# A change to a kernel

A Trainium2 kernel in raw Bass. Each change is traced through the code before it is run; then its result is given, and at the end why.

## The inputs

The reference program's inputs, by name, type and shape:

~~~text
x: float32 [100000, 128]
src: int32 [50000]
dst: int32 [50000]
edge_weight: float32 [50000]
L0_gnn_W1l: float32 [256, 128]
L0_gnn_b1l: float32 [256]
L0_gnn_W1r: float32 [256, 128]
L0_gnn_W2l: float32 [128, 256]
L0_gnn_b2l: float32 [128]
L0_gnn_W2r: float32 [128, 256]
L1_gnn_W1: float32 [128, 64]
L1_gnn_b1: float32 [64]
L1_gnn_W2: float32 [64, 128]
L1_gnn_b2: float32 [128]
L1_gnn_gamma: float32 [128]
L1_gnn_beta: float32 [128]
L2_gnn_bases: float32 [8, 128, 128]
L2_gnn_comp: float32 [1, 8]
L2_gnn_root: float32 [128, 128]
L2_gnn_bias: float32 [128]
L3_gnn_W1: float32 [128, 128]
L3_gnn_b1: float32 [128]
L3_gnn_W2: float32 [128, 128]
L3_gnn_b2: float32 [128]
~~~

## The kernel

This version passes the check below. Parts that the changes do not touch are left out, as marked.

~~~python
import concourse.bass as bass
from concourse import mybir
from contextlib import ExitStack
P = 128
D = 128
HID = 256
# ... lines 7 to 13 stand in the diff
ALPHA = 0.2
REC = 4
# ... lines 16 to 20 left out
AX = mybir.AxisListType
def slot(group, ring):
    return group[1] % ring
def turn(group, ring):
    t, k = group
    return t * (RING // ring) + k // ring
def number(group):
    return group[0] * RING + group[1]
def before(group):
    return (group[1] - 2) % RING, group[0] + (group[1] - 2) // RING + 1
def static(group):
    return isinstance(group[0], int)
def very_first(group):
    return static(group) and number(group) == 0
def ahead(group, n):
    return (group[0], group[1] + n)
class Shape:
    def __init__(self, nodes, edges):
        self.nodes, self.edges = nodes, edges
        self.groups = -(-nodes // (GROUP * RING)) * RING
        self.tail_group = nodes // GROUP
        self.tail = nodes - self.tail_group * GROUP
        self.padded = self.groups * GROUP
        self.per_part = -(-(edges + 1 + MAX_MAIN * P + OVER * P) // P)
# ... lines 45 to 56 stand in the diff
    assert s.edge_parts <= P and P * s.per_part >= s.edges + (MAX_MAIN + OVER) * P and s.tail % BLK == 0
    records = nc.dram_tensor("edge_records", [P * s.per_part + s.edges + OVER * P, REC], I32).ap()
# ... lines 59 to 64 left out
        def sb(name, shape, dt=F32):
            return ctx.enter_context(nc.sbuf_tensor(name, shape, dt))
        k = {}
        k["table"] = sb("group_table", [1, s.table * REC], I32)
        k["base"] = sb("group_base", [P, s.table])
        k["iota"] = sb("node_of_column", [P, GROUP])
        k["ident"] = sb("identity", [P, P])
        k["eps"] = sb("eps", [P, 1])
# ... lines 73 to 85 left out
        k["bias"] = sb("bias_s", [P, D])
# ... lines 87 to 92 left out
        for kind, x_of, rows, to, projected in (
                ("sage1", x, x, y_dram, p_dram), ("sage2", y_dram, p_dram, x1_dram, None),
                ("contrast", x1_dram, x1_dram, x2_dram, None), ("basis", x2_dram, x2_dram, x3_dram, None),
                ("weighted", x3_dram, x3_dram, out, None)):
# ... lines 97 to 102 left out
        def sb(name, shape, dt=F32):
            return ctx.enter_context(nc.sbuf_tensor(name, shape, dt))
# ... lines 105 to 133 left out
        cleared = sem("cleared")
# ... lines 135 to 246 left out
def node_pass(nc, s, k, kind, span, records, x_dram, rows_dram, out_dram, p_dram):
    base_group, end_group, MAIN = span
# ... lines 249 to 254 stand in the diff
    weighted = kind == "weighted"
    final = kind == "weighted"
    cols = MAIN + BLK
    width = D + 2 if degree else D
    with ExitStack() as ctx:
        def sb(name, shape, dt=F32):
            return ctx.enter_context(nc.sbuf_tensor(f"{kind}{base_group}_{name}", shape, dt))
        def pb(name, cols):
            return ctx.enter_context(nc.psum_tensor(f"{kind}{base_group}_{name}", [P, cols], F32))
# ... lines 264 to 271 left out
        xin = sb("xin", [P, RING, BLK, D])
        msg = sb("msg", [P, 2, MAIN, D])
        hi = sb("msg_hi", [P, 2, MAIN, width], F32R)
        lo = sb("msg_lo", [P, 2, MAIN, D], F32R)
# ... lines 276 to 287 stand in the diff
        meta_o = sb("ometa", [P, OVER, REC], I32)
        raw_o = sb("oraw", [P, OVER, D])
        msg_o = sb("omsg", [P, OVER, D])
        hi_o = sb("omsg_hi", [P, OVER, width], F32R)
        lo_o = sb("omsg_lo", [P, OVER, D], F32R)
        rel_o = sb("orel_dst", [P, OVER])
        S_o = sb("oonehot", [P, OVER, GROUP], F32R)
        st_o = sb("obn", [P, OVER, 6])
        mv_o = sb("omean_var", [P, OVER, 2])
        std_o = sb("ostd", [P, OVER])
        rstd_o = sb("orstd", [P, OVER])
        nb_o = sb("oneg_mean_rstd", [P, OVER])
        if degree:
            deg = sb("deg", [P, BLK])
            invg = sb("inv_deg", [P, BLK])
# ... lines 303 to 305 left out
            HT = sb("hiddenT", [P, 2, GROUP])
            p_s = sb("p_tile", [P, 2, BLK, D])
            agg = pb("agg", 1024)
            tr = pb("transposed", 1024)
            hid = pb("hidden", 1024)
# ... lines 311 to 334 stand in the diff
            tr = pb("transposed", 512)
            hid = pb("hidden", 512)
            outp = pb("out", 512)
        if kind == "basis":
            aT = sb("aggT", [P, GROUP])
            hT = sb("hT", [P, GROUP])
            tr = pb("transposed", 512)
            outp = pb("out", 512)
        if kind == "weighted":
            zT = sb("zT", [P, GROUP])
            gT = sb("hiddenT", [P, GROUP])
            hid = pb("hidden", 512)
            outp = pb("out", 512)
        meta_in = sems("meta_in", RING)
        x_in = sems("x_in", RING)
        raw_in = [sems(f"raw_in{c}_", RING) for c in range(MAIN)]
        seg = sems("onehot_built", RING)
        stats = sem("stats")
        moments = sem("moments")
        std_ready = sem("std")
        rstd_ready = sem("rstd")
        coef = sem("coef")
        relset = sem("rel")
        rows_ready = sems("rows_ready", RING)
        lo_ready = sems("lo_ready", RING)
        h_ready = sems("h_ready", RING)
# ... lines 361 to 363 left out
        out_ready = sems("out_ready", 2)
        stored = sems("stored", 2)
        cleared = sem("cleared")
        zeroed = sem("zeroed")
        tick = sem("tick")
# ... lines 369 to 372 left out
        o_moments = sem("omoments")
        o_std = sem("ostd")
        o_rstd = sem("orstd")
        o_coef = sem("ocoef")
# ... lines 377 to 388 left out
            p_stored = sems("p_stored", 2)
        dense = {n: sem(n) for n in {
# ... lines 391 to 404 stand in the diff
            return number(group) + base_group
        def done(count):
            return max(count, 0) if isinstance(count, int) else count
        def quads(eng, step, last=None):
# ... lines 409 to 419 left out
        final_group = (GROUPS // RING - 1, RING - 1)
# ... lines 421 to 423 left out
        def rounds_of(eng, group, body):
            most = -(-s.edges // (OVER * P))
            n = table(eng, group, 1, most)
            with eng.If(n > 0):
                before = table(eng, group, 2, most * s.table)
                with eng.Fori(0, n) as i:
                    body(i, before + i)
# ... lines 431 to 433 left out
        def _(sp):
            def load_meta(group):
                r, u = slot(group, RING), turn(group, RING)
                for c in range(MAIN):
                    sp.wait_ge(raw_in[c][r], u * 16)
                sp.wait_ge(seg[r], u)
                if weighted:
                    sp.wait_ge(lo_ready[r], u)
                    sp.wait_ge(rows_ready[r], u)
                first = table(sp, group, 0, s.edges)
                sp.dma_start(meta[:, r, :, :].rearrange("p c w -> p (c w)"),
                             records[bass.ds(first, MAIN * P), :].rearrange("(p c) w -> p (c w)", c=MAIN)
                             ).then_inc(meta_in[r], 16)
            def load_x(group, where, parts=P):
                r, u = slot(group, RING), turn(group, RING)
                if normed:
                    sp.wait_ge(xb_ready[r], u)
                    sp.wait_ge(h_ready[r], u)
                else:
                    sp.wait_ge(out_ready[slot(group, 2)], done(turn(group, 2) - 1))
                sp.dma_start(xin[0:parts, r, :, :].rearrange("p b f -> p (b f)"), rows_of(x_dram, where, parts * BLK)
                             ).then_inc(x_in[r], 16)
            def x_or_tail(group):
                g = node_group(group)
                if g < s.tail_group or (x_dram.shape[0] > s.nodes and g < s.groups):
                    load_x(group, g)
                elif g == s.tail_group and s.tail:
                    load_x(group, g, s.tail // BLK)
                else:
                    load_x(group, 0)
            def overflow(group):
                most = -(-s.edges // (OVER * P))
                n = table(sp, group, 1, most)
                with sp.If(n > 0):
                    first = table(sp, group, 0, s.edges)
                    before = table(sp, group, 2, s.table * most)
                    with sp.Fori(0, n) as i:
                        o = before + i
                        sp.wait_ge(o_rows, o + 1)
                        sp.wait_ge(o_seg, o + 1)
                        if weighted:
                            sp.wait_ge(o_lo, o + 1)
                        at = first + MAIN * P + i * (OVER * P)
                        sp.dma_start(meta_o[:, :, :].rearrange("p c w -> p (c w)"),
                                     records[bass.ds(at, OVER * P), :].rearrange("(p c) w -> p (c w)", c=OVER)
                                     ).then_inc(meta_o_in, 16)
            def store(group, parts=P):
# ... lines 481 to 484 left out
                sp.wait_ge(out_ready[q], turn(group, 2) + 1)
                sp.dma_start(rows_of(out_dram, g, parts * BLK), o_s[0:parts, q, :, :].rearrange("p b f -> p (b f)")
                             ).then_inc(stored[q], 16)
            def store_if(group):
                if static(group) and number(group) < 0:
                    return
                if static(group) and final and node_group(group) >= s.tail_group:
                    if node_group(group) == s.tail_group and s.tail:
                        store(group, s.tail // BLK)
# ... lines 494 to 512 stand in the diff
            full = GROUPS if not final else min(GROUPS, s.tail_group + (s.tail > 0) - base_group)
            for q in range(2):
                n = (full + 1 - q) // 2
                sp.wait_ge(stored[q], 16 * n)
# ... lines 517 to 526 stand in the diff
            pool.memset(zero_s[:, :], 0.0).then_inc(zeroed, 1)
            pool.memset(tick_s[:, 0:1], 0.0).then_inc(tick, 1)
            pool.memset(tick_s[:, 1:2], 0.0).then_inc(o_tick, 1)
            pool.wait_ge(zeroed, 1)
            if degree:
                for pad in (hi[:, :, :, D:D + 2], hi_o[:, :, D:D + 2]):
                    one = pad.bitcast(F32)
                    pool.memset(one[..., 0:1], 1.0)
                    pool.memset(one[..., 1:2], 0.0).then_inc(cleared, 1)
# ... lines 536 to 541 stand in the diff
            def gather(group):
                r, u = slot(group, RING), turn(group, RING)
                pool.wait_ge(meta_in[r], (u + 1) * 16)
                pool.wait_ge(rows_ready[r], u)
# ... lines 546 to 552 stand in the diff
                                            ).then_inc(raw_in[c][r], 16)
# ... lines 554 to 562 stand in the diff
                pool.wait_ge(o_rows, o + 1)
                if not normed:
                    pool.wait_ge(o_lo, o + 1)
                pool.wait_ge(o_tick, o + 1)
                pool.tensor_tensor(tick_s[:, 1:2], zero_s[:, :], zero_s[:, :], ALU.add).then_inc(o_tick, 1)
                for j in range(OVER):
# ... lines 569 to 574 stand in the diff
                pool.wait_ge(out_ready[slot(p, 2)], turn(p, 2) + 1)
                pool.tensor_tensor(ng_s[:, :, :], n_s[:, :, :], k["gamma"][:, :].unsqueeze(1).to_broadcast([P, BLK, D]),
# ... lines 577 to 593 stand in the diff
            def ln_moments(group):
                r, g = slot(group, RING), number(group)
# ... lines 596 to 602 stand in the diff
                last.then_inc(stats, 1)
# ... lines 604 to 620 stand in the diff
                dve.tensor_tensor(rel[:, q, :], mf[:, r, :, 1], k["base"][:, bass.ds(g + base_group, 1)].to_broadcast([P, MAIN]), ALU.subtract
                                  ).then_inc(relset, 1)
# ... lines 623 to 641 left out
            def overflow(group):
# ... lines 643 to 647 left out
                def body(i, o):
                    if normed:
# ... lines 650 to 653 left out
                        dve.wait_ge(o_stats, o + 1)
                        relative_over(o)
# ... lines 656 to 661 stand in the diff
                    dve.wait_ge(o_rel, o + 1)
                    for j in range(OVER):
                        last = dve.tensor_scalar(S_o[:, j, :], k["iota"][:, :], rel_o[:, j:j + 1], None, ALU.is_equal)
                    last.then_inc(o_seg, 1)
# ... lines 666 to 673 stand in the diff
                        for j in range(OVER):
# ... lines 675 to 679 left out
                    dve.tensor_tensor(lo_o[:, :, :], of, hi_o[:, :, 0:D].bitcast(F32), ALU.subtract).then_inc(o_lo, 1)
# ... lines 681 to 686 left out
            def out_sum(group):
                q = slot(group, 2)
                if kind == "contrast":
                    dve.wait_ge(dense["ng_ready"], number(group) + 1)
                    term = ng_s[:, :, :]
                else:
                    dve.wait_ge(dense["out_psum"], number(group) + 1)
# ... lines 694 to 700 stand in the diff
                dve.tensor_copy(hT[:, :], tr[:, 0:GROUP]).then_inc(dense["hT_ready"], 1)
            def degree_mean(group):
                g = number(group)
                dve.wait_ge(agg_done[slot(group, RING)], turn(group, RING) + 1)
# ... lines 705 to 708 left out
                dve.reciprocal(invg[:, :], deg[:, :]).then_inc(dense["inv_done"], 1)
# ... lines 710 to 714 left out
            def inverse_degree(group):
                dve.tensor_copy(invg[:, :], k["inv"][:, bass.ds(node_group(group) * BLK, BLK)]).then_inc(dense["inv_copied"], 1)
                dve.wait_ge(dense["inv_copied"], number(group) + 1)
            def neighbour_difference(group):
                inverse_degree(group)
# ... lines 720 to 760 stand in the diff
                prev = None if very_first(group) else ahead(group, -1)
# ... lines 762 to 771 left out
                if kind == "sage2":
                    prepare(ahead(group, 1))
                    inverse_degree(group)
                    dve.wait_ge(agg_done[r], turn(group, RING) + 1)
# ... lines 776 to 787 stand in the diff
                        enhance(prev)
                    square_sum(group)
# ... lines 790 to 804 stand in the diff
                    if prev:
# ... lines 806 to 812 stand in the diff
            dve.sem_inc(o_lo, 1)
# ... lines 814 to 829 stand in the diff
        @block.scalar
        def _(act):
            def ln_std(group):
# ... lines 833 to 839 stand in the diff
                    ins.then_inc(ready, 1)
# ... lines 841 to 860 left out
            def own(group):
# ... lines 862 to 868 left out
                if kind != "weighted":
                    act.wait_ge(dense["hT_psum"], done(g - KEEP + 1))
                for b in range(BLK):
                    c = MAIN + b
                    last = act.activation(h[:, slot(group, KEEP), b, :], xin[:, r, b, :], ACT.Relu, bias=nb[:, q, c:c + 1], scale=rstd[:, q, c:c + 1])
# ... lines 874 to 882 stand in the diff
                    act.wait_ge(o_lo, o + 1)
# ... lines 884 to 892 left out
            def projection(group):
                q = slot(group, 2)
                act.wait_ge(dense["out_psum"], number(group) + 1)
# ... lines 896 to 918 stand in the diff
                    own(nxt)
# ... lines 920 to 924 left out
                    for m, (psum, ready) in enumerate((("hid_a", "HT_a"), ("hid_b", "HT_b"))):
                        act.wait_ge(d[psum], g + 1)
# ... lines 927 to 932 stand in the diff
                    act.wait_ge(d["hid_psum"], g + 1)
# ... lines 934 to 949 stand in the diff
                if kind == "weighted":
                    ln_std(ahead(group, 2))
                    act.wait_ge(d["hid_psum"], g + 1)
                    act.wait_ge(d["out_psum"], g)
                    act.activation(gT[:, :], hid[:, :], ACT.Relu, bias=k["v1"][:, 0:1]).then_inc(d["gT_ready"], 1)
# ... lines 955 to 973 stand in the diff
                        if degree:
                            at = (b // 2) * 512 + (b % 2) * width
                            one = first and b % 2 == 0
                        else:
                            at = b * D
                            one = first and b == 0
# ... lines 980 to 993 stand in the diff
                    ins = pe.transpose(psum[:, b * P:(b + 1) * P], of[:, b, :], k["ident"][:, :])
                return ins
            def outputs(group):
                g, prev = number(group), ahead(group, -1)
                pe.wait_ge(dense["HT_a"], g + 1)
                pe.wait_ge(dense["HT_b"], g + 1)
                pe.wait_ge(out_ready[slot(prev, 2)], turn(prev, 2) + 1)
                pe.wait_ge(p_ready[slot(prev, 2)], turn(prev, 2) + 1)
                for half in range(2):
                    for b in range(BLK):
                        at = half * GROUP + b * D
                        for m in range(2):
                            ins = pe.matmul(outp[:, at:at + D], HT[:, m, b * P:(b + 1) * P],
                                            k["W2"][:, m, half * D:(half + 1) * D], start=m == 0, stop=m == 1)
                ins.then_inc(dense["out_psum"], 1)
            def step(group):
                g, q, r = number(group), slot(group, 2), slot(group, RING)
                d = dense
                pe.wait_ge(lo_ready[r], turn(group, RING) + 1)
                pe.wait_ge(seg[r], turn(group, RING) + 1)
# ... lines 1014 to 1034 stand in the diff
                    pe.wait_ge(d["gT_ready"], g)
                    pe.matmul(hid[:, :], k["V1"][:, :], zT[:, :], start=True, stop=True).then_inc(d["hid_psum"], 1)
                    pe.wait_ge(d["gT_ready"], g + 1)
                    pe.wait_ge(out_ready[(q + 1) % 2], turn(ahead(group, 1), 2))
                    for b in range(BLK):
                        ins = pe.matmul(outp[:, b * D:(b + 1) * D], gT[:, b * P:(b + 1) * P], k["V2"][:, :], start=True, stop=True)
# ... lines 1041 to 1047 stand in the diff
                pe.wait_ge(h_ready[r], turn(group, RING) + 1)
                pe.wait_ge(d["hT_ready"], g)
                transposes(tr[:, 0:GROUP], h[:, slot(group, KEEP), :, :]).then_inc(d["hT_psum"], 1)
# ... lines 1051 to 1117 left out
~~~

## The check

Each version is built for the chip and then run in the instruction-level simulator with its race detector on. The run must end, and the outputs must be finite and agree with the reference within bounds. A version can fail by a data race, a semaphore race, a deadlock, NaN or inf, wrong values, a read of memory that it has not written, or a refusal by the build. The simulator fills memory that was never written with NaN and refuses most reads of bytes that still belong to an earlier tile.

## Change 1, to the kernel above

~~~diff
--- before.py
+++ after.py
@@ -7,7 +7,8 @@
 HALF = 64
 BLK = 4
 GROUP = P * BLK
-MAX_MAIN = 6
+CHUNKS = (12, 5, 2)
+MAX_MAIN = CHUNKS[0]
 OVER = 8
 RING = 4
 EPS = 1e-5
@@ -45,12 +46,10 @@
         while edges % self.per_part:
             self.per_part += 1
         self.edge_parts = edges // self.per_part
-        self.table = self.groups + RING + 1
-        first, second = RING * (self.groups // 64), RING * (self.groups * 17 // 256)
-        cuts = [c for c in (0, first, second, self.groups) if c == 0 or c >= 2 * RING]
-        cuts = sorted(set(cuts))
-        mains = (2 * MAX_MAIN // 3, MAX_MAIN // 3) if len(cuts) < 4 else (MAX_MAIN, 2 * MAX_MAIN // 3, MAX_MAIN // 3)
-        self.spans = [(a, b, m) for a, b, m in zip(cuts, cuts[1:], mains)]
+        self.table = self.groups + RING + 2
+        cuts = [c for c in (RING * (self.groups // 96), RING * (self.groups * 20 // 256)) if c >= 2 * RING]
+        cuts = [0] + cuts + [self.groups]
+        self.spans = [(a, b, m) for a, b, m in zip(cuts, cuts[1:], CHUNKS[-len(cuts) + 1:])]
 def gnn_kernel(nc, x, src, dst, edge_weight, W1l, b1l, W1r, W2cat, b2l, C1, c1, C2, c2, gamma, beta,
                bases, comp, root, bias, V1, v1, V2, v2, out):
     s = Shape(x.shape[0], src.shape[0])
@@ -249,6 +248,7 @@
     GROUPS = end_group - base_group
     LAG = {"sage1": 1, "sage2": 0, "contrast": 2, "basis": 1, "weighted": 1}[kind]
     KEEP = RING if kind == "contrast" else 2
+    X_AHEAD = 3
     normed = kind != "sage2"
     node_major = kind in ("sage1", "sage2", "contrast")
     degree = kind == "sage1"
@@ -276,12 +276,20 @@
         rel = sb("rel_dst", [P, 2, MAIN])
         S = sb("onehot", [P, 2, MAIN, GROUP], F32R)
         st = sb("bn", [P, cols, 6])
-        mv = sb("mean_var", [P, cols, 2])
+        mv = sb("mean_var", [P, 2, cols, 2])
         std = sb("std", [P, cols])
-        rstd = sb("rstd", [P, 2, cols])
+        if kind == "contrast":
+            powers = cols + 2 * BLK
+            exponents = sb("exponents", [P, powers])
+            exponents_o = sb("oexponents", [P, OVER])
+            pow_x = sb("pow_in", [P, 2, powers])
+            rstd = sb("pow_out", [P, 2, powers])
+            var_o = sb("ovar", [P, OVER])
+        else:
+            rstd = sb("rstd", [P, 2, cols])
         nb = sb("neg_mean_rstd", [P, 2, cols])
         h = sb("h", [P, KEEP, BLK, D])
-        xb = sb("x_plus_bias", [P, KEEP, BLK, D])
+        xb = sb("x_plus_bias", [P, RING, BLK, D])
         o_s = sb("out_tile", [P, 2, BLK, D])
         zero_s = sb("zero", [1, 1])
         tick_s = sb("tick", [1, 2])
@@ -311,24 +319,20 @@
             outp = pb("out", 1024)
             sums = agg[:, :].rearrange("p (k c) -> p k c", k=2)[:, :, 0:2 * width].rearrange("p k (j c) -> p k j c", c=width)
         else:
-            agg = pb("agg", 512)
+            sum_banks = pb("agg", 1024)
         if kind == "sage2":
             invg = sb("inv_deg", [P, BLK])
         if kind == "contrast":
             invg = sb("inv_deg", [P, BLK])
             diff = sb("diff", [P, BLK, D])
             sq = sb("sq", [P, BLK, D])
-            ssq = sb("ssq", [P, BLK])
-            nrm = sb("norm", [P, BLK])
             th = sb("tanh", [P, BLK])
             ta = sb("alpha_tanh", [P, BLK])
             hT = sb("hT", [P, GROUP])
             hc = sb("hiddenT", [HALF + 1, GROUP])
-            e_s = sb("enhanced", [P, BLK, D])
+            e_s = sb("enhanced", [P, 2, BLK, D])
             st2 = sb("bn2", [P, BLK, 6])
             mv2 = sb("mean_var2", [P, BLK, 2])
-            std2 = sb("std2", [P, BLK])
-            rstd2 = sb("rstd2", [P, BLK])
             nb2 = sb("nb2", [P, BLK])
             n_s = sb("normed", [P, BLK, D])
             ng_s = sb("normed_gamma", [P, BLK, D])
@@ -391,14 +395,17 @@
             "sage1": ["deg_max", "inv_done", "mean_ready", "hT_psum", "mT_psum", "hT_ready", "mT_ready", "hid_a",
                       "hid_b", "HT_a", "HT_b", "out_psum"],
             "sage2": ["inv_copied"],
-            "contrast": ["inv_copied", "diff_done", "sq_done", "ssq_done", "norm_done", "tanh_done", "ta_done", "hT_psum", "hT_ready",
-                         "hid_psum", "hc_ready", "out_psum", "e_done", "st2_done", "mv2_done", "std2_done",
-                         "rstd2_done", "coef2", "n_ready", "ng_ready"],
+            "contrast": ["inv_copied", "diff_done", "sq_done", "ssq_done", "pow_clear", "pow_in", "pow_done", "tanh_done",
+                         "ta_done", "hT_psum", "hT_ready", "hid_psum", "hc_ready", "out_psum", "e_done", "st2_done",
+                         "mv2_done", "coef2", "n_ready", "ng_ready", "o_var"],
             "basis": ["hT_psum", "hT_ready", "aT_ready", "out_psum"],
             "weighted": ["zT_ready", "hid_psum", "gT_ready", "out_psum"],
         }[kind]}
         passed = ExitStack()
         block = passed.enter_context(nc.Block())
+        def agg_of(group):
+            q = slot(group, 2)
+            return agg[:, :] if degree else sum_banks[:, q * 512:(q + 1) * 512]
         mf = meta[:, :, :, :].bitcast(F32)
         mof = meta_o[:, :, :].bitcast(F32)
         def node_group(group):
@@ -494,19 +501,20 @@
                     return
                 store(group)
             def step(group):
-                load_meta(ahead(group, 4))
-                load_x(ahead(group, 3), node_group(ahead(group, 3)))
                 overflow(group)
+                load_x(ahead(group, X_AHEAD), node_group(ahead(group, X_AHEAD)))
                 store_if(ahead(group, -LAG))
+                load_meta(ahead(group, 5))
             def last(group):
-                load_meta(ahead(group, 4))
-                x_or_tail(ahead(group, 3))
                 overflow(group)
+                x_or_tail(ahead(group, X_AHEAD))
                 store_if(ahead(group, -LAG))
-            for g in range(4):
+                load_meta(ahead(group, 5))
+            for g in range(RING):
                 load_meta((0, g))
-            for g in range(3):
+            for g in range(X_AHEAD):
                 load_x((0, g), base_group + g)
+            load_meta((0, RING))
             quads(sp, step, last)
             for lag in range(LAG - 1, -1, -1):
                 store_if(ahead(final_group, -lag))
@@ -517,10 +525,10 @@
                 if degree:
                     sp.wait_ge(p_stored[q], 16 * n)
             for r in range(RING):
-                sp.wait_ge(meta_in[r], 16 * ((GROUPS + 4 + RING - 1 - r) // RING))
-                sp.wait_ge(x_in[r], 16 * ((GROUPS + 3 + RING - 1 - r) // RING))
+                sp.wait_ge(meta_in[r], 16 * ((GROUPS + 5 + RING - 1 - r) // RING))
+                sp.wait_ge(x_in[r], 16 * ((GROUPS + X_AHEAD + RING - 1 - r) // RING))
                 for c in range(MAIN):
-                    sp.wait_ge(raw_in[c][r], 16 * ((GROUPS + 3 + RING - 1 - r) // RING))
+                    sp.wait_ge(raw_in[c][r], 16 * ((GROUPS + 4 + RING - 1 - r) // RING))
         bias_of = {"sage1": "b2l", "contrast": "beta", "basis": "bias", "weighted": "v2"}
         @block.gpsimd
         def _(pool):
@@ -536,6 +544,11 @@
             if kind == "contrast":
                 pool.memset(hc[HALF:HALF + 1, :], 1.0).then_inc(cleared, 1)
                 pool.wait_ge(cleared, 1)
+                pool.memset(exponents_o[:, :], -0.5)
+                pool.memset(exponents[:, 0:cols], -0.5)
+                pool.memset(exponents[:, cols:cols + BLK], 0.5)
+                pool.memset(exponents[:, cols + BLK:powers], -0.5).then_inc(cleared, 1)
+                pool.wait_ge(cleared, 2)
             def carry(n, sem_):
                 pool.wait_ge(sem_, n)
                 pool.tensor_tensor(tick_s[:, 0:1], zero_s[:, :], zero_s[:, :], ALU.add).then_inc(sem_, 1)
@@ -546,7 +559,7 @@
                 if not normed:
                     pool.wait_ge(lo_ready[r], u)
                 if not static(group):
-                    carry(number(group) - (RING + 2), tick)
+                    carry(number(group) - (2 * RING - 1), tick)
                 for c in range(MAIN):
                     pool.indirect_dma_start(raw[:, r, c, :], None, rows_dram,
                                             bass.IndirectOffsetOnAxis(ap=meta[:, r, c, 0:1], axis=0)
@@ -554,9 +567,9 @@
             def add_bias(group):
                 r, q = slot(group, RING), slot(group, 2)
                 pool.wait_ge(x_in[r], (turn(group, RING) + 1) * 16)
-                pool.wait_ge(out_ready[q], done(turn(group, 2) - (KEEP // 2 - 1)))
+                pool.wait_ge(out_ready[q], done(turn(group, 2) - 1))
                 b = k[bias_of[kind]][:, :]
-                pool.tensor_tensor(xb[:, slot(group, KEEP), :, :], xin[:, r, :, :], b.unsqueeze(1).to_broadcast([P, BLK, D]), ALU.add
+                pool.tensor_tensor(xb[:, r, :, :], xin[:, r, :, :], b.unsqueeze(1).to_broadcast([P, BLK, D]), ALU.add
                                    ).then_inc(xb_ready[r], 1)
             def overflow(i, o):
                 pool.wait_ge(meta_o_in, (o + 1) * 16)
@@ -569,6 +582,19 @@
                     pool.indirect_dma_start(raw_o[:, j, :], None, rows_dram,
                                             bass.IndirectOffsetOnAxis(ap=meta_o[:, j, 0:1], axis=0)
                                             ).then_inc(raw_o_in[j], 16)
+                if kind == "contrast":
+                    pool.wait_ge(dense["o_var"], o + 1)
+                    pool.tensor_tensor(rstd_o[:, :], var_o[:, :], exponents_o[:, :], ALU.pow).then_inc(o_std, 1)
+            def raise_powers(n):
+                q, g = slot(n, 2), number(n)
+                pool.wait_ge(dense["pow_in"], g + 1)
+                p = ahead(n, -2)
+                pool.wait_ge(coef, done(g - 1))
+                pool.wait_ge(h_ready[slot(p, RING)], done(turn(p, RING) + 1))
+                pool.wait_ge(rows_ready[slot(p, RING)], done(turn(p, RING) + 1))
+                pool.wait_ge(dense["tanh_done"], done(g - 3))
+                pool.wait_ge(dense["n_ready"], done(g - 4))
+                pool.tensor_tensor(rstd[:, q, :], pow_x[:, q, :], exponents[:, :], ALU.pow).then_inc(dense["pow_done"], 1)
             def times_gamma(group):
                 pool.wait_ge(dense["n_ready"], number(group) + 1)
                 p = ahead(group, -1)
@@ -577,17 +603,24 @@
                                    ALU.mult).then_inc(dense["ng_ready"], 1)
             def step(group):
                 rounds_of(pool, group, overflow)
-                gather(ahead(group, 3))
+                gather(ahead(group, 4))
                 if normed:
                     add_bias(ahead(group, 1))
-                if kind == "contrast" and not very_first(group):
-                    times_gamma(ahead(group, -1))
-            for g in range(3):
+                if kind == "contrast":
+                    if not (static(group) and number(group) < 2):
+                        times_gamma(ahead(group, -2))
+                    raise_powers(ahead(group, 2))
+            for g in range(RING):
                 gather((0, g))
             if normed:
                 add_bias((0, 0))
+            if kind == "contrast":
+                for g in range(2):
+                    raise_powers((0, g))
             quads(pool, step)
             if kind == "contrast":
+                times_gamma(ahead(final_group, -1))
+                raise_powers(ahead(final_group, 3))
                 times_gamma(final_group)
         @block.vector
         def _(dve):
@@ -596,7 +629,8 @@
                 for c in range(MAIN):
                     dve.wait_ge(raw_in[c][r], (turn(group, RING) + 1) * 16)
                 dve.wait_ge(x_in[r], (turn(group, RING) + 1) * 16)
-                dve.wait_ge(std_ready, g)
+                if kind != "contrast":
+                    dve.wait_ge(std_ready, done(g - 1))
                 for c in range(cols):
                     of = raw[:, r, c, :] if c < MAIN else xin[:, r, c - MAIN, :]
                     last = dve.bn_stats(st[:, c, :], of)
@@ -604,17 +638,24 @@
                 dve.wait_ge(stats, g + 1)
                 relative(group)
                 for c in range(cols):
-                    last = dve.bn_aggr(mv[:, c, :], st[:, c, :])
+                    last = dve.bn_aggr(mv[:, slot(group, 2), c, :], st[:, c, :])
                 last.then_inc(moments, 1)
+                if kind == "contrast":
+                    dve.wait_ge(moments, g + 1)
+                    dve.wait_ge(dense["pow_done"], done(g - 1))
+                    ins = dve.tensor_scalar(pow_x[:, slot(group, 2), 0:cols], mv[:, slot(group, 2), :, 1], EPS, None, ALU.add)
+                    if static(group) and g < 2:
+                        ins.then_inc(dense["pow_in"], 1)
             def ln_coefficients(group):
                 q, g = slot(group, 2), number(group)
-                dve.wait_ge(std_ready, g + 1)
+                dve.wait_ge(dense["pow_done"] if kind == "contrast" else std_ready, g + 1)
                 p = ahead(group, -2)
                 dve.wait_ge(h_ready[slot(p, RING)], turn(p, RING) + 1)
                 dve.wait_ge(rows_ready[slot(p, RING)], turn(p, RING) + 1)
-                dve.reciprocal(rstd[:, q, :], std[:, :]).then_inc(rstd_ready, 1)
-                dve.wait_ge(rstd_ready, g + 1)
-                dve.scalar_tensor_tensor(nb[:, q, :], mv[:, :, 0], -1.0, rstd[:, q, :], ALU.mult, ALU.mult).then_inc(coef, 1)
+                if kind != "contrast":
+                    dve.reciprocal(rstd[:, q, :], std[:, :]).then_inc(rstd_ready, 1)
+                    dve.wait_ge(rstd_ready, g + 1)
+                dve.scalar_tensor_tensor(nb[:, q, :], mv[:, q, :, 0], -1.0, rstd[:, q, 0:cols], ALU.mult, ALU.mult).then_inc(coef, 1)
             def relative(group):
                 r, q, g = slot(group, RING), slot(group, 2), number(group)
                 dve.wait_ge(meta_in[r], (turn(group, RING) + 1) * 16)
@@ -656,6 +697,9 @@
                         for j in range(OVER):
                             last = dve.bn_aggr(mv_o[:, j, :], st_o[:, j, :])
                         last.then_inc(o_moments, 1)
+                        if kind == "contrast":
+                            dve.wait_ge(o_moments, o + 1)
+                            dve.tensor_scalar(var_o[:, :], mv_o[:, :, 1], EPS, None, ALU.add).then_inc(dense["o_var"], 1)
                     else:
                         relative_over(o)
                     dve.wait_ge(o_agg, o + 1)
@@ -666,8 +710,9 @@
                     if normed:
                         dve.wait_ge(o_std, o + 1)
                         dve.wait_ge(o_rows, o + 1)
-                        dve.reciprocal(rstd_o[:, :], std_o[:, :]).then_inc(o_rstd, 1)
-                        dve.wait_ge(o_rstd, o + 1)
+                        if kind != "contrast":
+                            dve.reciprocal(rstd_o[:, :], std_o[:, :]).then_inc(o_rstd, 1)
+                            dve.wait_ge(o_rstd, o + 1)
                         dve.scalar_tensor_tensor(nb_o[:, :], mv_o[:, :, 0], -1.0, rstd_o[:, :], ALU.mult, ALU.mult).then_inc(o_coef, 1)
                     dve.wait_ge(o_rows, o + 2)
                     if weighted:
@@ -694,7 +739,7 @@
                     term = (outp[:, GROUP:2 * GROUP] if kind == "sage1" else outp[:, :]).rearrange("p (b c) -> p b c", b=BLK)
                 dve.wait_ge(stored[q], turn(group, 2) * 16)
                 dve.wait_ge(xb_ready[slot(group, RING)], turn(group, RING) + 1)
-                dve.tensor_tensor(o_s[:, q, :, :], term, xb[:, slot(group, KEEP), :, :], ALU.add).then_inc(out_ready[q], 1)
+                dve.tensor_tensor(o_s[:, q, :, :], term, xb[:, slot(group, RING), :, :], ALU.add).then_inc(out_ready[q], 1)
             def copy_hT(group, read):
                 dve.wait_ge(dense["hT_psum"], number(group) + 1)
                 dve.wait_ge(dense[read], number(group))
@@ -720,41 +765,46 @@
                 dve.wait_ge(agg_done[slot(group, RING)], turn(group, RING) + 1)
                 dve.wait_ge(dense["sq_done"], number(group))
                 for b in range(BLK):
-                    last = dve.scalar_tensor_tensor(diff[:, b, :], agg[:, b * D:(b + 1) * D], invg[:, b:b + 1],
+                    last = dve.scalar_tensor_tensor(diff[:, b, :], agg_of(group)[:, b * D:(b + 1) * D], invg[:, b:b + 1],
                                                     h[:, slot(group, KEEP), b, :], ALU.mult, ALU.subtract)
                 last.then_inc(dense["diff_done"], 1)
             def square_sum(group):
-                g = number(group)
+                g, q = number(group), slot(group, 2)
                 dve.wait_ge(dense["sq_done"], g + 1)
-                dve.wait_ge(dense["norm_done"], g)
-                dve.tensor_reduce(ssq[:, :], sq[:, :, :], AX.X, ALU.add).then_inc(dense["ssq_done"], 1)
+                dve.wait_ge(dense["pow_done"], g + 1)
+                dve.tensor_reduce(pow_x[:, q, cols:cols + BLK], sq[:, :, :], AX.X, ALU.add).then_inc(dense["ssq_done"], 1)
+                if very_first(group):
+                    dve.memset(pow_x[:, q, cols + BLK:powers], 1.0).then_inc(dense["pow_in"], 1)
             def enhance(group):
-                g = number(group)
+                g, q = number(group), slot(group, 2)
                 dve.wait_ge(dense["tanh_done"], g + 1)
                 dve.tensor_scalar(ta[:, :], th[:, :], ALPHA, None, ALU.mult).then_inc(dense["ta_done"], 1)
                 dve.wait_ge(dense["ta_done"], g + 1)
                 dve.wait_ge(dense["out_psum"], g + 1)
-                dve.wait_ge(dense["n_ready"], g)
+                dve.wait_ge(dense["n_ready"], done(g - 1))
                 for b in range(BLK):
-                    last = dve.scalar_tensor_tensor(e_s[:, b, :], outp[:, b * D:(b + 1) * D], ta[:, b:b + 1],
+                    last = dve.scalar_tensor_tensor(e_s[:, q, b, :], outp[:, b * D:(b + 1) * D], ta[:, b:b + 1],
                                                     h[:, slot(group, KEEP), b, :], ALU.mult, ALU.add)
                 last.then_inc(dense["e_done"], 1)
                 dve.wait_ge(dense["e_done"], g + 1)
-                dve.wait_ge(dense["mv2_done"], g)
                 for b in range(BLK):
-                    last = dve.bn_stats(st2[:, b, :], e_s[:, b, :])
+                    last = dve.bn_stats(st2[:, b, :], e_s[:, q, b, :])
                 last.then_inc(dense["st2_done"], 1)
                 dve.wait_ge(dense["st2_done"], g + 1)
             def enhanced_moments(group):
+                g, q = number(group), slot(ahead(group, 3), 2)
                 for b in range(BLK):
                     last = dve.bn_aggr(mv2[:, b, :], st2[:, b, :])
                 last.then_inc(dense["mv2_done"], 1)
+                dve.wait_ge(dense["mv2_done"], g + 1)
+                dve.wait_ge(dense["pow_done"], g + 2)
+                dve.tensor_scalar(pow_x[:, q, cols + BLK:powers], mv2[:, :, 1], EPS, None, ALU.add).then_inc(dense["pow_in"], 1)
             def enhanced_coefficients(group):
-                g = number(group)
-                dve.wait_ge(dense["std2_done"], g + 1)
-                dve.reciprocal(rstd2[:, :], std2[:, :]).then_inc(dense["rstd2_done"], 1)
-                dve.wait_ge(dense["rstd2_done"], g + 1)
-                dve.scalar_tensor_tensor(nb2[:, :], mv2[:, :, 0], -1.0, rstd2[:, :], ALU.mult, ALU.mult).then_inc(dense["coef2"], 1)
+                g, q = number(group), slot(ahead(group, 3), 2)
+                dve.wait_ge(dense["pow_done"], g + 4)
+                dve.wait_ge(dense["n_ready"], g)
+                dve.scalar_tensor_tensor(nb2[:, :], mv2[:, :, 0], -1.0, rstd[:, q, cols + BLK:powers], ALU.mult, ALU.mult
+                                         ).then_inc(dense["coef2"], 1)
             def step(group):
                 g, q, r = number(group), slot(group, 2), slot(group, RING)
                 d = dense
@@ -776,12 +826,14 @@
                     dve.wait_ge(x_in[r], (turn(group, RING) + 1) * 16)
                     dve.wait_ge(stored[q], turn(group, 2) * 16)
                     for b in range(BLK):
-                        last = dve.scalar_tensor_tensor(o_s[:, q, b, :], agg[:, b * D:(b + 1) * D], invg[:, b:b + 1],
+                        last = dve.scalar_tensor_tensor(o_s[:, q, b, :], agg_of(group)[:, b * D:(b + 1) * D], invg[:, b:b + 1],
                                                         xin[:, r, b, :], ALU.mult, ALU.add)
                     last.then_inc(out_ready[q], 1)
                 if kind == "contrast":
-                    if not (static(group) and number(group) < 2):
-                        out_sum(ahead(group, -2))
+                    second = None if static(group) and number(group) < 2 else ahead(group, -2)
+                    ln_coefficients(ahead(group, 1))
+                    if second:
+                        enhanced_coefficients(second)
                     neighbour_difference(group)
                     copy_hT(group, "hid_psum")
                     if prev:
@@ -790,15 +842,14 @@
                     if prev:
                         enhanced_moments(prev)
                     prepare(ahead(group, 1))
-                    ln_coefficients(ahead(group, 2))
-                    if prev:
-                        enhanced_coefficients(prev)
+                    if second:
+                        out_sum(second)
                 if kind == "basis":
                     if prev:
                         out_sum(prev)
                     copy_hT(group, "out_psum")
                     dve.wait_ge(agg_done[r], turn(group, RING) + 1)
-                    dve.tensor_copy(aT[:, :], agg[:, :]).then_inc(d["aT_ready"], 1)
+                    dve.tensor_copy(aT[:, :], agg_of(group)).then_inc(d["aT_ready"], 1)
                     ln_coefficients(ahead(group, 2))
                     prepare(ahead(group, 1))
                 if kind == "weighted":
@@ -806,7 +857,7 @@
                         out_sum(prev)
                     dve.wait_ge(agg_done[r], turn(group, RING) + 1)
                     dve.wait_ge(d["hid_psum"], g)
-                    dve.tensor_copy(zT[:, :], agg[:, :]).then_inc(d["zT_ready"], 1)
+                    dve.tensor_copy(zT[:, :], agg_of(group)).then_inc(d["zT_ready"], 1)
                     ln_coefficients(ahead(group, 2))
                     prepare(ahead(group, 1))
             dve.sem_inc(o_seg, 1)
@@ -814,16 +865,22 @@
             dve.sem_inc(o_coef, 1)
             if degree:
                 dve.wait_ge(cleared, 2)
+            if kind == "contrast":
+                dve.memset(pow_x[:, :, :], 1.0).then_inc(dense["pow_clear"], 1)
+                dve.wait_ge(dense["pow_clear"], 1)
             if normed:
-                for g in range(2):
-                    ln_moments((0, g))
-                    ln_coefficients((0, g))
+                ln_moments((0, 0))
+                ln_coefficients((0, 0))
+                ln_moments((0, 1))
+                if kind != "contrast":
+                    ln_coefficients((0, 1))
             prepare((0, 0))
             quads(dve, step)
             if kind == "contrast":
-                out_sum(ahead(final_group, -1))
+                enhanced_coefficients(ahead(final_group, -1))
                 enhance(final_group)
                 enhanced_moments(final_group)
+                out_sum(ahead(final_group, -1))
                 enhanced_coefficients(final_group)
             if LAG:
                 out_sum(final_group)
@@ -833,7 +890,7 @@
                 g = number(group)
                 act.wait_ge(moments, g + 1)
                 act.wait_ge(rstd_ready, g)
-                act.activation(std[:, :], mv[:, :, 1], ACT.Sqrt, bias=k["eps"][:, 0:1]).then_inc(std_ready, 1)
+                act.activation(std[:, :], mv[:, slot(group, 2), :, 1], ACT.Sqrt, bias=k["eps"][:, 0:1]).then_inc(std_ready, 1)
             def normal_rows(to, hi_to, of, bias, scale, weight, ready, count):
                 ins = act.activation(to, of, ACT.Relu, bias=bias, scale=scale)
                 if weighted:
@@ -874,9 +931,10 @@
                 last.then_inc(h_ready[r], 1)
             def overflow(i, o):
                 if normed:
-                    act.wait_ge(o_moments, o + 1)
-                    act.wait_ge(o_coef, o + 1)
-                    act.activation(std_o[:, :], mv_o[:, :, 1], ACT.Sqrt, bias=k["eps"][:, 0:1]).then_inc(o_std, 1)
+                    if kind != "contrast":
+                        act.wait_ge(o_moments, o + 1)
+                        act.wait_ge(o_coef, o + 1)
+                        act.activation(std_o[:, :], mv_o[:, :, 1], ACT.Sqrt, bias=k["eps"][:, 0:1]).then_inc(o_std, 1)
                     act.wait_ge(o_coef, o + 2)
                 act.wait_ge(o_agg, o + 1)
                 if weighted:
@@ -896,23 +954,26 @@
                 act.wait_ge(p_stored[q], turn(group, 2) * 16)
                 op = outp[:, 0:GROUP].rearrange("p (b c) -> p b c", b=BLK)
                 act.activation(p_s[:, q, :, :], op, ACT.Copy).then_inc(p_ready[q], 1)
-            def enhanced_std(group):
-                g = number(group)
-                act.wait_ge(dense["mv2_done"], g + 1)
-                act.wait_ge(dense["rstd2_done"], g)
-                act.activation(std2[:, :], mv2[:, :, 1], ACT.Sqrt, bias=k["eps"][:, 0:1]).then_inc(dense["std2_done"], 1)
+            def tanh(group):
+                act.wait_ge(dense["pow_done"], number(group) + 3)
+                act.wait_ge(dense["ta_done"], number(group))
+                act.activation(th[:, :], rstd[:, slot(group, 2), cols:cols + BLK], ACT.Tanh).then_inc(dense["tanh_done"], 1)
             def enhanced_norm(group):
                 g = number(group)
                 act.wait_ge(dense["coef2"], g + 1)
                 act.wait_ge(dense["ng_ready"], g)
                 for b in range(BLK):
-                    last = act.activation(n_s[:, b, :], e_s[:, b, :], ACT.Identity, bias=nb2[:, b:b + 1], scale=rstd2[:, b:b + 1])
+                    c = cols + BLK + b
+                    last = act.activation(n_s[:, b, :], e_s[:, slot(group, 2), b, :], ACT.Identity, bias=nb2[:, b:b + 1],
+                                          scale=rstd[:, slot(ahead(group, 3), 2), c:c + 1])
                 last.then_inc(dense["n_ready"], 1)
             def step(group):
                 g, q = number(group), slot(group, 2)
                 d = dense
                 nxt, prev = ahead(group, 1), None if very_first(group) else ahead(group, -1)
                 rounds_of(act, group, overflow)
+                if kind == "contrast" and prev:
+                    tanh(prev)
                 rows(nxt)
                 if kind == "sage1":
                     ln_std(ahead(group, 2))
@@ -927,6 +988,8 @@
                         act.wait_ge(d["out_psum"], g)
                         act.activation(HT[:, m, :], hid[:, m * 512:(m + 1) * 512], ACT.Relu, bias=k["b1l"][:, m:m + 1]).then_inc(d[ready], 1)
                 if kind == "contrast":
+                    if not (static(group) and number(group) < 2):
+                        enhanced_norm(ahead(group, -2))
                     act.wait_ge(d["diff_done"], g + 1)
                     act.wait_ge(d["ssq_done"], g)
                     act.activation(sq[:, :, :], diff[:, :, :], ACT.Square).then_inc(d["sq_done"], 1)
@@ -934,16 +997,6 @@
                     act.wait_ge(d["out_psum"], g)
                     act.activation(hc[0:HALF, :], hid[0:HALF, :], ACT.Relu, bias=k["c1"][:, 0:1]).then_inc(d["hc_ready"], 1)
                     own(nxt)
-                    ln_std(ahead(group, 2))
-                    act.wait_ge(d["ssq_done"], g + 1)
-                    act.activation(nrm[:, :], ssq[:, :], ACT.Sqrt).then_inc(d["norm_done"], 1)
-                    if prev:
-                        enhanced_std(prev)
-                    act.wait_ge(d["norm_done"], g + 1)
-                    act.wait_ge(d["ta_done"], g)
-                    act.activation(th[:, :], nrm[:, :], ACT.Tanh).then_inc(d["tanh_done"], 1)
-                    if prev:
-                        enhanced_norm(prev)
                 if kind == "basis":
                     ln_std(ahead(group, 2))
                     own(nxt)
@@ -955,19 +1008,22 @@
                     own(nxt)
             act.sem_inc(o_rows, 1)
             if normed:
-                ln_std((0, 0))
-                ln_std((0, 1))
+                if kind != "contrast":
+                    ln_std((0, 0))
+                    ln_std((0, 1))
                 own((0, 0))
             rows((0, 0))
             quads(act, step)
             if kind == "sage1":
                 projection(final_group)
             if kind == "contrast":
-                enhanced_std(final_group)
+                tanh(final_group)
+                enhanced_norm(ahead(final_group, -1))
                 enhanced_norm(final_group)
         @block.tensor
         def _(pe):
-            def sum_chunk(S_c, hi_c, lo_c, first, last):
+            def sum_chunk(group, S_c, hi_c, lo_c, first, last):
+                agg = agg_of(group)
                 if node_major:
                     for b in range(BLK):
                         W_ = S_c[:, b * P:(b + 1) * P]
@@ -980,14 +1036,14 @@
                         pe.matmul(agg[:, at:at + width], W_, hi_c[:, 0:width], start=one, stop=False, skip_group_check=True)
                         ins = pe.matmul(agg[:, at:at + D], W_, lo_c, start=False, stop=last, skip_group_check=True)
                 else:
-                    pe.matmul(agg[:, :], hi_c, S_c, start=first, stop=False, skip_group_check=True)
-                    ins = pe.matmul(agg[:, :], lo_c, S_c, start=False, stop=last, skip_group_check=True)
+                    pe.matmul(agg, hi_c, S_c, start=first, stop=False, skip_group_check=True)
+                    ins = pe.matmul(agg, lo_c, S_c, start=False, stop=last, skip_group_check=True)
                 return ins
-            def overflow(i, o):
+            def overflow(group, i, o):
                 pe.wait_ge(o_lo, o + 2)
                 pe.wait_ge(o_seg, o + 2)
                 for j in range(OVER):
-                    ins = sum_chunk(S_o[:, j, :], hi_o[:, j, :], lo_o[:, j, :], False, False)
+                    ins = sum_chunk(group, S_o[:, j, :], hi_o[:, j, :], lo_o[:, j, :], False, False)
                 ins.then_inc(o_agg, 1)
             def transposes(psum, of):
                 for b in range(BLK):
@@ -1014,21 +1070,21 @@
                 if kind == "sage1":
                     pe.wait_ge(d["mean_ready"], g)
                 elif kind == "basis":
-                    pe.wait_ge(d["aT_ready"], g)
+                    pe.wait_ge(d["aT_ready"], done(g - 1))
                 elif kind == "weighted":
-                    pe.wait_ge(d["zT_ready"], g)
+                    pe.wait_ge(d["zT_ready"], done(g - 1))
                 elif kind == "contrast":
-                    pe.wait_ge(d["diff_done"], g)
+                    pe.wait_ge(d["diff_done"], done(g - 1))
                 else:
-                    pe.wait_ge(out_ready[(q + 1) % 2], turn(ahead(group, 1), 2))
-                sum_chunk(S[:, q, 0, :], hi[:, q, 0, :], lo[:, q, 0, :], True, False)
-                rounds_of(pe, group, overflow)
+                    pe.wait_ge(out_ready[q], turn(group, 2))
+                sum_chunk(group, S[:, q, 0, :], hi[:, q, 0, :], lo[:, q, 0, :], True, False)
+                rounds_of(pe, group, lambda i, o: overflow(group, i, o))
                 if kind == "weighted":
                     for c in range(1, MAIN):
-                        sum_chunk(S[:, q, c, :], hi[:, q, c, :], lo[:, q, c, :], False, False)
+                        sum_chunk(group, S[:, q, c, :], hi[:, q, c, :], lo[:, q, c, :], False, False)
                     pe.wait_ge(h_ready[r], turn(group, RING) + 1)
                     for b in range(BLK):
-                        ins = pe.matmul(agg[:, b * P:(b + 1) * P], h[:, q, b, :], k["ident"][:, :], start=False, stop=b == BLK - 1,
+                        ins = pe.matmul(agg_of(group)[:, b * P:(b + 1) * P], h[:, q, b, :], k["ident"][:, :], start=False, stop=b == BLK - 1,
                                         skip_group_check=True)
                     ins.then_inc(agg_done[r], 1)
                     pe.wait_ge(d["zT_ready"], g + 1)
@@ -1041,7 +1097,7 @@
                     ins.then_inc(d["out_psum"], 1)
                     return
                 for c in range(1, MAIN):
-                    ins = sum_chunk(S[:, q, c, :], hi[:, q, c, :], lo[:, q, c, :], False, c == MAIN - 1)
+                    ins = sum_chunk(group, S[:, q, c, :], hi[:, q, c, :], lo[:, q, c, :], False, c == MAIN - 1)
                 ins.then_inc(agg_done[r], 1)
                 if kind == "sage2":
                     return
~~~

### Trace

1. The diff in order.
   - `CHUNKS = (12, 5, 2)` and `MAX_MAIN`. `s.table` grows by one; `cuts` and `spans` are rebuilt.
   - `X_AHEAD`, `mv` doubled, `pow_x`/`rstd`/`exponents`/`var_o` added for contrast, `xb` on RING slots, `sum_banks` of two banks, `e_s` doubled.
   - The semaphore list, and `agg_of`.
   - SP: metadata five ahead, step order, final counts.
   - Pool: exponents, gather four ahead, carry constant, `add_bias` wait, overflow power, `raise_powers`, `times_gamma` two behind.
   - DVE: moments, coefficients, overflow variance, `square_sum`, `enhance`, step order, prologue, epilogue.
   - ACT: Sqrt calls removed, `tanh` and `enhanced_norm` moved.
   - PE: `agg_of`, and waits relaxed by one group.

2. Spans. At 24 groups or fewer `cuts` is `[0, G]` and `CHUNKS[-1:]` gives (2,). One inner cut gives `CHUNKS[-2:]`, two give all three. G=192 gives cuts 8 and 60, both multiples of RING. The last metadata index is groups-1+5 = groups+4, inside a table of groups+6. A read of 12*128 records from `first <= edges` fits, since `per_part` counts MAX_MAIN. The setup lines that fill the table are left out.

3. Space. At MAIN=12 in contrast: `S` 49152, `raw` about 24576, `msg`, `hi`, `lo` 12288 each, `xin`, `xb`, `h` 8192 each, `o_s` 4096, overflow tiles about 32768, dense tiles about 16384. That is 188416 bytes before small tiles and constants. The Trainium skill gives about 208 KiB usable, 212992 bytes. Constants depend on G and on left-out lines, so the total cannot be formed. It may come close and stays a risk. PSUM: contrast holds 2+1+1+1 = 5 banks; sage1 is unchanged.

4. Metadata ring. Is slot 1 free when `load_meta(5)` overwrites group 1 in step 0? It waits `raw_in[c][1] >= 16` and `seg[1] >= 1`; weighted adds `lo_ready` and `rows_ready`. DVE builds group 1 in step 0, so the wait is met. Prologue `load_meta((0, 4))` needs `seg[0] >= 1`, produced by `prepare((0, 0))` before DVE steps. At the end there are GROUPS+5 metadata loads and GROUPS+4 gathers, matching the final waits.

5. Gather. `gather(g+4)` needs `rows_ready` of g, from ACT step g-1, and metadata from SP step g-1. Carry at g=4: number 8, minus 7, is 1, met by the memset; the next trip needs 2. The former constant also gave g-3.

6. `xb` on four slots. `add_bias(g+1)` needs `out_ready >= turn-1`: group 5 has turn 2 and waits for 1, so group 1, the earlier owner of slot 1, is summed. `out_sum` reads the same RING slot.

7. Sum banks. Group g writes bank g%2 and waits for `diff_done`, `aT_ready` or `zT_ready >= g-1`, so the g-2 reader finished. Sage2 waits `out_ready[q] >= turn(group, 2)`, the same owner. PE and DVE may work at once, but on different banks, which the Trainium skill's PSUM page allows.

8. `st` and `mv` in the Sqrt kinds. The wait fell to `done(g - 1)`. Can `bn_stats` overtake the previous `bn_aggr`? In basis and weighted `ln_coefficients(group+2)` waits `std_ready` of that group before the next moments, and that needs `moments`. Sage1's placement is left out; its ACT still issues `ln_std(group+2)`.

9. The `pow_in` count. Moments 0 and 1 give 1 and 2, `square_sum(0)` gives 3, and `enhanced_moments(g)` gives g+4. Raise 0, 1, 2, 3 wait for 1, 2, 3, 4. Raise 3 reads slot 1: moments of 3, squares of 1, variance of 0. The squares and variance are written in DVE step 1, with the increment on the last write. The `ln_moments` call in the step is left out; ACT and the other kinds imply group+2. The rest of each slot starts at 1.0 behind `pow_clear`, so raise 0 and 1 read no unwritten bytes.

10. Overwriting `pow_x`: moments g wait `pow_done >= g-1`, squares g wait g+1, enhanced g waits g+2. Each names the last raise on that slot. Overwriting `rstd`: raise n waits for coefficient n-2, `h` and rows of n-2, tanh of n-4 and norm of n-5. With n=6 these are `coef >= 5`, `tanh_done >= 3`, `n_ready >= 2`, covering everything raise 4 supplied.

11. `e_s` and `mv2`. `enhance(g)` waits `n_ready >= g-1`, freeing e_s slot g%2 from g-2. The removed `mv2_done` wait is replaced by `mv2_done >= g+1` inside `enhanced_moments`. Coefficients g-2 read `mv2` in step g before moments g-1 overwrite it, with DVE's own `ta_done` wait between them.

12. Deadlock question for contrast step 5. DVE coefficients 6 need `pow_done >= 7`, raise 6 in Pool step 4, which needs enhanced moments 3 in DVE step 4. Coefficients of 3 need the same 7. ACT norm 3 follows, then Pool gamma 3, then DVE `out_sum(3)` at the step's end. Pool's raise 7 needs `pow_in >= 8`, enhanced moments 4, earlier in DVE step 5, which needs tanh 4 and `pow_done >= 7`. No cycle.

13. The last trip F. Pool raise F+2 needs F+3 from enhanced moments F-1. Raise F+3 needs `coef >= F+2`: groups 0 to F+1 give exactly F+2. It also needs tanh F-1 and norm F-2, both in ACT step F. DVE's `enhanced_coefficients(F-1)`, `enhance(F)`, moments F, `out_sum(F-1)`, then coefficients F need `pow_done >= F+4`; Pool reaches it after `times_gamma(F-1)`, whose inputs precede. Closed.

14. Overflow in contrast. Pool starts the gathers before waiting on `o_var`, so DVE gets its rows. `rstd_o` is overwritten only after `o_rows >= o+1`; `var_o` only after DVE saw the previous `o_std`.

15. Legality. `pow` on Pool has all-SBUF operands of equal shape, [P, cols+8] or [P, 8]. Bases are variance plus eps, or squares under exponent 0.5, so results stay finite. Exponents are written before `cleared` 2. The Trainium skill does not say whether Pool takes `pow`.

16. No ordering fault was found. The riskiest new access is Pool's overwrite of `rstd`, closed by the five waits in `raise_powers`. Space at MAIN=12 and the `pow` operation are the remaining doubts. The forecast is a pass.

Verdict before the run: it passes the check (chance of passing: 75 in 100).

### Result

The version failed with a data race.

~~~text
RaceCondition: Single-core race (core 0)
READ(contrast0_h) without proper synchronization with prior op WRITE(contrast0_h) which is Activation instruction #3452, but this READ is only synchronized with Activation instructions through #3451.
Prior Instruction I-35287 : ACT Activation wait:S[contrast0_hT_psum]>=0 out=[dt.float32@contrast0_h_set+512:[[2048, 128], [1, 128]]] in=[dt.float32@contrast0_xin_set+512:[[2048, 128], [1, 128]], dt.float32@contrast0_neg_mean_rstd_set+28:[[32, 128], [1, 1]], dt.float32@contrast0_pow_out_set+36:[[48, 128], [1, 1]], 0] func=ActivationFunctionType.Relu 
Current Instruction I-33902 : DVE TensorScalarPtr wait:S[contrast0_sq_done]>=1 out=[dt.float32@contrast0_diff_set:[[512, 128], [1, 128]]] in=[dt.float32@contrast0_agg_set+512:[[1024, 128], [1, 128]], dt.float32@contrast0_inv_deg_set:[[4, 128], [1, 1]], dt.float32@contrast0_h_set+512:[[2048, 128], [1, 128]]] op0=AluOpType.mult reverse0=False op1=AluOpType.subtract reverse1=False apply_transpose=False is_tensor_scalar_addr=False is_scalar_tensor_tensor=True is_tensor_tensor_scan=False negate_second_output=False 
~~~

## Trying a fix

The ACT write puts h at offset 512, slot 1, with coefficient offsets 28 and 36 (MAIN=12): it is `own` of group 1, its own wait being `hT_psum`>=0. The DVE read is `neighbour_difference` of group 1, waiting `sq_done`>=1. `Square` of group 0 precedes `own` of group 1 on ACT, so that wait does not cover the write. Before, `ln_coefficients(ahead(group, 2))` in the preceding DVE step waited for a `std_ready` that ACT raised after `own`. The change moved contrast to `pow_done`; `ln_coefficients(ahead(group, 1))` and `raise_powers` cover h only through group-1. The reader must wait for `h_ready` of its own group. Placed in `neighbour_difference`, the wait also covers `enhance`, which reads that slot later on the same queue. PE transposes already wait for `h_ready`.

~~~diff
--- before.py
+++ after.py
@@ -765,4 +765,5 @@
                 dve.wait_ge(agg_done[slot(group, RING)], turn(group, RING) + 1)
                 dve.wait_ge(dense["sq_done"], number(group))
+                dve.wait_ge(h_ready[slot(group, RING)], turn(group, RING) + 1)
                 for b in range(BLK):
                     last = dve.scalar_tensor_tensor(diff[:, b, :], agg_of(group)[:, b * D:(b + 1) * D], invg[:, b:b + 1],
~~~

The count turn+1 names exactly the `own` call for the group read, including its last block. For group g, ACT reaches it in step g-1, needing coefficients of g and `hT` of g-1, both from DVE step g-1, so no cycle appears. No space or increment is added. The remaining risk is another ordering that the removed Sqrt calls supplied in left-out lines, or a fault in the later kinds and spans; a pass is likelier than not. Chance of passing: 77 in 100.

The patched version passed the check.

The run confirms that the added `h_ready` wait removes the race without a deadlock; the patched version was not run on a chip. The patch cures the fault: `neighbour_difference` now waits for the last block that it reads. It gives up only the unsafe overlap of that read with `own` of the same group, and nothing of the change. The forecast's need for "coefficients of g" in `own` rests on left-out lines. The printed code shows no other place to mend.

## Why change 1 failed

The deciding rule comes from the code and the message: a reader on another engine must wait for something raised after the write. Before the change, `ln_std(ahead(group, 2))` stood behind `own(nxt)` on ACT, so DVE's later wait for its increment carried the write of `h` along. The Trainium skill's architecture page calls unsynchronised access between independent engines a real hazard: a chip could subtract unwritten or stale `h`, depending on timing.

The trace in hindsight. No step visited `neighbour_difference` as a reader of `h`. Step 1 recorded for ACT "Sqrt calls removed" but never listed what DVE's wait on them had covered. Step 10 treated `h_ready` only as protection for overwriting `rstd`, and step 11 followed `e_s` and `mv2`, not the `h` operand beside them.

Step 16's "No ordering fault was found" therefore rested on an order that nobody had looked for: that group g's `h` was ready before the difference in DVE step g. PE waits for `h_ready` before its transposes, but DVE waits for the resulting `hT_psum` only in `copy_hT`, after the difference. The patched version puts the missing wait in front of the read.

Step 12 is loosely worded: enhanced moments 4 itself asks only for `pow_done >= 6`, and the 7 comes through tanh 4 and the earlier coefficients. Its no-cycle finding holds.

To carry over. When work moves off an engine and its semaphore wait goes with it, list every earlier read and write on that engine that the old wait covered by queue order. For each later access on another engine that conflicts with one of them, find a surviving wait, direct or through a chain of waits, for an increment that can be raised only once the earlier access is complete, as here once the write of `h` is.
